# A change to a kernel

A Trainium2 kernel in raw Bass. Each change is traced through the code before it is run; then its result is given, and at the end why.

## The inputs

The reference program's inputs, by name, type and shape:

~~~text
x: float32 [3125, 128]
src: int32 [53125]
dst: int32 [53125]
edge_attr_32: float32 [53125, 32]
L0_gnn_Wq: float32 [128, 128]
L0_gnn_bq: float32 [128]
L0_gnn_Wk: float32 [128, 128]
L0_gnn_bk: float32 [128]
L0_gnn_Wv: float32 [128, 128]
L0_gnn_bv: float32 [128]
L0_gnn_We: float32 [32, 8]
L0_gnn_be: float32 [8]
L0_gnn_Wo: float32 [128, 128]
L0_gnn_bo: float32 [128]
L1_gnn_W: float32 [128, 128]
L1_gnn_b: float32 [128]
~~~

## The kernel

This version passes the check below. Parts that the changes do not touch are left out, as marked.

~~~python
from contextlib import ExitStack
import numpy as np
import concourse.bass as bass
from concourse import mybir
F32 = mybir.dt.float32
BF16 = mybir.dt.bfloat16
I32 = mybir.dt.int32
ALU = mybir.AluOpType
ACT = mybir.ActivationFunctionType
AX_X = mybir.AxisListType.X
P = 128
N = 3125
NT = 25
NPAD = NT * P
E = 53125
T = 13
GE = P * T
GROUPS = -(-E // GE)
H = 8
DH = 16
D = 128
EF = 32
C = H * (DH + 1)
HT = H * T
BIG = -1.0e30
EPS_LN = 1e-5
ATANH_MAX = 1.0 - 1e-5
SERIES_BELOW = 0.125
HI, LO = 50, 64
PCH = 5
CH = [(0, 4), (4, 8), (8, 12), (12, 13)]
NCH = len(CH)
TA = CH[2][1]
class Steps:
    def __init__(self, nc, eng, sem, base):
        self.nc, self.eng, self.sem, self.base, self.k = nc, eng, sem, base, 0
    def mark(self, ins):
        self.k += 1
        ins.then_inc(self.sem, 1)
    def sync(self):
        self.eng.wait_ge(self.sem, self.base + self.k)
    def then(self, ins):
        self.mark(ins)
        self.eng.wait_ge(self.sem, self.base + self.k)
    def check(self, total):
        assert self.k == total, (self.k, total)
def wait_apart(eng, sem, value, passed):
    if not isinstance(value, int):
        value = eng.to_reg(value)
    eng.wait_ge(*passed)
    eng.wait_ge(sem, value)
NA = 11
NB = 5
N1 = 13
SC = H + C + 1
TILES = GROUPS * T
NE = 14
NN = 2
NE1 = 1
NN1 = 13
def rsqrt(link, y, v, t):
    nc_v = link.nc.vector
    link.then(nc_v.tensor_scalar(y.bitcast(I32), v.bitcast(I32), 1, None, ALU.logical_shift_right))
    link.then(nc_v.tensor_scalar(y.bitcast(I32), y.bitcast(I32), -1.0, float(0x5F3759DF), ALU.mult, ALU.add))
    for _ in range(3):
        link.then(nc_v.tensor_tensor(t, y, y, ALU.mult))
        link.then(nc_v.scalar_tensor_tensor(out=t, in0=t, scalar=-0.5, in1=v, op0=ALU.mult, op1=ALU.mult))
        link.then(nc_v.scalar_tensor_tensor(out=y, in0=t, scalar=1.5, in1=y, op0=ALU.add, op1=ALU.mult))
def build(nc, x, src_t, dst_t, dst_before, dst_after, dst_first, attr, wqkv, bqkv, we, be, wo, bo, w1t, b1,
          ident_in, iota_in, imj_in, out):
    q_tab = nc.dram_tensor("q_tab", (NPAD, D), F32, kind="Internal").ap()
    kv_tab = nc.dram_tensor("kv_tab", (NPAD, 2 * D), F32, kind="Internal").ap()
    x2_tab = nc.dram_tensor("x2_tab", (NPAD, D + 1), F32, kind="Internal").ap()
    hs_tab = nc.dram_tensor("hs_tab", (NPAD, D), F32, kind="Internal").ap()
    dinv_tab = nc.dram_tensor("dinv_tab", (NPAD, 1), F32, kind="Internal").ap()
    od_tab = nc.dram_tensor("od_tab", (NPAD, 1), F32, kind="Internal").ap()
    state_tab = nc.dram_tensor("state_tab", (NPAD, SC), F32, kind="Internal").ap()
    sum_tab = nc.dram_tensor("sum_tab", (NPAD, D), F32, kind="Internal").ap()
    line_tab = nc.dram_tensor("line_tab", (2 * GROUPS, P), F32, kind="Internal").ap()
    with ExitStack() as ctx:
        def sb(name, shape, dt=F32):
            return ctx.enter_context(nc.sbuf_tensor(name, shape, dt))
        def pb(name, shape, dt=F32):
            return ctx.enter_context(nc.psum_tensor(name, shape, dt))
        def sem(name):
            return ctx.enter_context(nc.semaphore(name))
# ... lines 87 to 142 left out
        S = sb("S", [P, 2, T, P])
        ST = sb("ST", [P, 2, T, P])
# ... lines 145 to 160 left out
        R = sb("R", [P, 2, C + 1])
# ... lines 162 to 185 left out
        faults = sb("faults", [P, 1])
        faults_row = sb("faults_row", [1, P])
        orderly_i = sb("orderly_i", [1, 1], I32)
        e_query = kv[:, 0, 0, 0:D]
        e_kv = kv[:, 0, 1, :]
        e_old = kv[:, 0, 2, 0:SC]
        e_new = kv[:, 0, 3, 0:SC]
        e_prod = kv[:, 0, 4, 0:D]
        same_dst, same_src, far_dst, dst_rep, src_rep = [ST[:, 0, i, :] for i in range(5)]
        sc_rep = S[:, 0, 0:H, :]
        sc_seen = S[:, 1, 0:H, :]
        e_wv = wv[:, 0, :]
        e_attr = attr_s[0:EF, 0, 3, :]
        e_idx = sb("e_idx", [P, 2], I32)
        e_ids = sb("e_ids", [P, 2])
        e_sc = sb("e_sc", [P, H])
        e_max = sb("e_max", [P, H])
        e_exp = sb("e_exp", [P, 2, H])
        e_od = sb("e_od", [P, 2])
        ps_q = [pb(f"ps_q{i}", [P, 512]) for i in range(2)]
        ps_s = [pb(f"ps_s{i}", [P, 512]) for i in range(2)]
        ps_b = pb("ps_b", [P, 512])
        ps_r = pb("ps_r", [P, 512])
        ps_c = pb("ps_c", [P, 512])
        ps_f = pb("ps_f", [P, 512])
        p_bias = ps_c[:, 384:384 + HT]
        p_v1 = ps_b[0:H, 128:256]
        p_c1 = ps_b[:, 256:256 + H]
        p_v2 = ps_b[0:H, 288:416]
        p_c2 = ps_b[:, 416:416 + H]
        p_rc = ps_c[:, 0:C + 1]
        p_fb = ps_c[:, 256:256 + H]
        s_in = sem("s_in")
        s_w = sem("s_w")
        s_xin = [sem(f"s_xin{i}") for i in range(NT // PCH)]
        s_od_st = sem("s_od_st")
        s_line_st = sem("s_line_st")
        s_line = sem("s_line")
        s_pool0 = sem("s_pool0")
        s_dv0 = sem("s_dv0")
        s_reset = sem("s_reset")
        s_reset8 = sem("s_reset8")
        s_base = sem("s_base")
        s_part = sem("s_part")
        s_partT = sem("s_partT")
        s_partrow = sem("s_partrow")
        s_ber = sem("s_ber")
        s_zero = sem("s_zero")
        s_xn = sem("s_xn")
        s_xnT = sem("s_xnT")
        s_hT = sem("s_hT")
        s_qkvp = sem("s_qkvp")
        s_qkv = sem("s_qkv")
        s_tab = [sem(f"s_tab{i}") for i in range(2)]
        s_oh = sem("s_oh")
        s_hist = sem("s_hist")
        s_od = sem("s_od")
        s_idx = sem("s_idx")
        s_attr = [sem(f"s_attr{i}") for i in range(2)]
        s_qwin = [sem(f"s_qwin{i}") for i in range(2)]
        s_xwin = [sem(f"s_xwin{i}") for i in range(2)]
        s_kv = [[sem(f"s_kv{i}_{c}") for c in range(NCH)] for i in range(2)]
        s_S = sem("s_S")
        s_Sa = sem("s_Sa")
        s_Sab = sem("s_Sab")
        s_nloc = sem("s_nloc")
        s_stp = sem("s_stp")
        s_st = sem("s_st")
        s_qt = sem("s_qt")
        s_prod = sem("s_prod")
        s_bias = sem("s_bias")
        s_sc = sem("s_sc")
        s_v1 = sem("s_v1")
        s_v1T = sem("s_v1T")
        s_cf = sem("s_cf")
        s_cfT = sem("s_cfT")
        s_v2 = sem("s_v2")
        s_v2T = sem("s_v2T")
        s_cb = sem("s_cb")
        s_cbT = sem("s_cbT")
        s_dfac = sem("s_dfac")
        s_fac = sem("s_fac")
        s_facd = sem("s_facd")
        s_z = sem("s_z")
        s_p = sem("s_p")
        s_wv = sem("s_wv")
        s_agg = sem("s_agg")
        s_rc = sem("s_rc")
        s_R = sem("s_R")
        s_agn = sem("s_agn")
        s_agTp = sem("s_agTp")
        s_agT = sem("s_agT")
        s_o = sem("s_o")
        s_x2 = sem("s_x2")
        s_x2st = sem("s_x2st")
        s_xn2 = sem("s_xn2")
        s_xn2T = sem("s_xn2T")
        s_h2T = sem("s_h2T")
        s_h1 = sem("s_h1")
        s_nc = sem("s_nc")
        s_ln = sem("s_ln")
        s_dinv = sem("s_dinv")
        s_b1d = sem("s_b1d")
        s_hs = sem("s_hs")
        s_hsst = sem("s_hsst")
        s_dA = sem("s_dA")
        s_dB = sem("s_dB")
        s_dM = sem("s_dM")
        s_pad = sem("s_pad")
        s_x2l = [sem(f"s_x2l{i}") for i in range(NT // PCH)]
        s_odl = sem("s_odl")
        s_dvst = sem("s_dvst")
        s_odw = sem("s_odw")
        s_faults = sem("s_faults")
        s_faultsT = sem("s_faultsT")
        s_orderly = sem("s_orderly")
        s_idx1 = sem("s_idx1")
        s_xw1 = [sem(f"s_xw1{i}") for i in range(2)]
        s_g1 = [sem(f"s_g1{i}") for i in range(2)]
        s_S1 = sem("s_S1")
        s_agg1 = sem("s_agg1")
        s_R1 = sem("s_R1")
        s_ss1 = sem("s_ss1")
        s_zz1 = sem("s_zz1")
        s_norm1 = sem("s_norm1")
        s_th1 = sem("s_th1")
        s_y1 = sem("s_y1")
        s_yst = sem("s_yst")
        s_d1 = sem("s_d1")
        (s_e_blank, s_e_init, s_e_idx, s_e_attr, s_e_rep, s_e_repT, s_e_bias, s_e_sc, s_e_scT, s_e_z, s_e_exp, s_e_wv,
         s_e_sum, s_e_new, s_e_own) = (s_stp, s_st, s_qt, s_prod, s_bias, s_sc, s_v1, s_v1T, s_cf, s_cfT, s_v2, s_v2T,
                                       s_cb, s_cbT, s_dA)
        s_e_got = s_kv[0]
        s_e_put = s_attr
        (s_n_got, s_n_agn, s_n_agTp, s_n_agT, s_n_o, s_n_x2, s_n_put, s_n_own) = (
            s_xwin[0], s_agn, s_agTp, s_agT, s_o, s_x2, s_x2st, s_dB)
        (s_e_blank1, s_e_init1, s_e_idx1, s_e_put1, s_e_rep1, s_e_repT1, s_e_same1, s_e_sum1, s_e_new1, s_e_own1) = (
            s_dfac, s_fac, s_facd, s_z, s_p, s_wv, s_agg, s_agg1, s_rc, s_R1)
        s_e_got1 = s_g1
        (s_n_got1, s_n_z1, s_n_ss1, s_n_norm1, s_n_th1, s_n_y1, s_n_put1, s_n_own1) = (
            s_xw1[0], s_zz1, s_ss1, s_norm1, s_th1, s_y1, s_yst, s_d1)
        block = ctx.enter_context(nc.Block())
        def node_rows(tab):
            return tab.rearrange("(p n) d -> p n d", n=NT)
        turned = [ps_f, ps_c]
        def h1_of(i):
            bank = [ps_q[0], ps_q[1], ps_s[0], ps_s[1], ps_b, ps_r, turned[1]][i // 4]
            return bank[:, i % 4 * D:(i % 4 + 1) * D]
        def known(g):
            return isinstance(g, int)
        def orderly(eng, passed):
            wait_apart(eng, s_orderly, 1, passed)
            return eng.to_reg(eng.value_load(orderly_i[0:1, 0:1], min_val=0, max_val=1))
        @block.sync
        def _(sp):
            for c in range(NT // PCH):
                rows = slice(PCH * c, PCH * c + PCH)
                sp.dma_start(xt[:, rows, 0:D], node_rows(x)[:, rows, :]).then_inc(s_xin[c], 16)
            for dst, src in ((wqkv_s[:], wqkv), (bqkv_s[:], bqkv.partition_broadcast(P)), (ident[:], ident_in)):
                sp.dma_start(dst, src).then_inc(s_w, 16)
            for dst, src in ((iota[:], iota_in), (imj[:], imj_in),
                             (dst_i[:].rearrange("p g t -> p (g t)"), dst_t),
                             (src_i[:].rearrange("p g t -> p (g t)"), src_t),
                             (before_i[:], dst_before), (after_i[:], dst_after),
                             (first_i[:], dst_first.partition_broadcast(P)), (be_s[:], be), (wo_s[:], wo),
                             (bo_s[:], bo), (w1_s[:], w1t), (b1_s[:], b1.partition_broadcast(P))):
                sp.dma_start(dst, src).then_inc(s_in, 16)
            sp.wait_ge(s_pool0, 1)
            for k in range(4):
                sp.dma_start(we4[EF * k:EF * k + EF, H * k:H * k + H], we).then_inc(s_in, 16)
            for c in range(NT // PCH):
                sp.wait_ge(s_qkv, PCH * (c + 1))
                rows = slice(PCH * c, PCH * c + PCH)
                sp.dma_start(node_rows(q_tab)[:, rows, :], qkv[:, c % 2, :, 0:D]).then_inc(s_tab[c % 2], 16)
                sp.dma_start(node_rows(kv_tab)[:, rows, :], qkv[:, c % 2, :, D:3 * D]).then_inc(s_tab[c % 2], 16)
            sp.wait_ge(s_partrow, 2)
            sp.dma_start(line_tab, part_rows[:]).then_inc(s_line_st, 16)
            sp.wait_ge(s_line_st, 16)
            sp.dma_start(line[:], line_tab.partition_broadcast(H)).then_inc(s_line, 16)
            sp.wait_ge(s_base, 1)
            sp.wait_ge(s_tab[0], 32 * 3)
            sp.wait_ge(s_tab[1], 32 * 2)
            def base_of(g):
                return sp.value_load(base_i[0:1, g:g + 1] if known(g) else base_i[0:1, bass.ds(g, 1)],
                                     min_val=0, max_val=N - P)
            def load_edges(g, b):
                if not (known(g) and g < 2):
                    wait_apart(sp, s_bias, g - 1, (s_base, 1))
                sp.dma_start(attr_s[:, b, 0:3, :],
                             attr[bass.ds(g, 1), 0:3 * P, :].rearrange("o (k p) e -> p (o k) e", p=P)).then_inc(s_attr[b], 16)
                sp.dma_start(attr_s[0:EF, b, 3, :],
                             attr[bass.ds(g, 1), 3 * P:T * EF, :].rearrange("o p e -> p (o e)")).then_inc(s_attr[b], 16)
                w = base_of(g)
                if not (known(g) and g < 2):
                    wait_apart(sp, s_qt, NCH * (g - 1), (s_base, 1))
                sp.dma_start(qwin[:, b, :], q_tab[bass.ds(w, P), :]).then_inc(s_qwin[b], 16)
            def load_nodes(g, b):
                w = base_of(g)
                if not (known(g) and g < 2):
                    wait_apart(sp, s_x2, 2 * g - 2, (s_base, 1))
                sp.dma_start(xwin[:, b, 0:D], x[bass.ds(w, P), :]).then_inc(s_xwin[b], 16)
            def store_nodes(g, b):
                w = base_of(g)
                wait_apart(sp, s_x2, 2 * g + 2, (s_base, 1))
                if not (known(g) and g == 0):
                    wait_apart(sp, s_x2st, 16 * g, (s_base, 1))
                sp.dma_start(x2_tab[bass.ds(w, P), :], x2[:, b, :]).then_inc(s_x2st, 16)
            in_order = orderly(sp, (s_base, 1))
            with sp.If_eq(in_order, 1):
                load_edges(0, 0)
                load_edges(1, 1)
                load_nodes(0, 0)
                load_nodes(1, 1)
                sp.wait_ge(s_zero, 1)
                sp.dma_start(x2_tab[N:NPAD, :], zero_rows[:]).then_inc(s_pad, 16)
                with sp.Fori(1, GROUPS // 2) as n:
                    for b in range(2):
                        load_edges(2 * n + b, b)
                        store_nodes(2 * n + b - 2, b)
                        load_nodes(2 * n + b, b)
                store_nodes(GROUPS - 2, 0)
                sp.wait_ge(s_od, GROUPS)
                sp.dma_start(od_tab.rearrange("(h l) o -> h (l o)", l=LO), od_s[:]).then_inc(s_od_st, 16)
                sp.wait_ge(s_od_st, 16)
                sp.dma_start(od_t[:], od_tab.rearrange("(p n) o -> p (n o)", n=NT)).then_inc(s_odl, 16)
                store_nodes(GROUPS - 1, 1)
                sp.wait_ge(s_x2st, 16 * GROUPS)
                sp.wait_ge(s_pad, 16)
            with sp.Else():
                sp.wait_ge(s_e_blank, 3)
                for i in range(NT):
                    sp.dma_start(state_tab[P * i:P * i + P, :], e_new).then_inc(s_e_init, 16)
                sp.dma_start(od_tab.rearrange("(p n) o -> p (n o)", n=NT), od_t[:]).then_inc(s_e_init, 16)
                with sp.Fori(0, TILES) as k:
                    wait_apart(sp, s_e_idx, 2 * k + 2, (s_base, 1))
                    sp.dma_start(e_attr, attr.rearrange("g (t e) p -> (g t) e p", e=EF)[bass.ds(k, 1)]
                                 .rearrange("o e p -> e (o p)")).then_inc(s_e_attr, 16)
                sp.wait_ge(s_e_put[0], 16 * TILES)
                sp.wait_ge(s_e_put[1], 16 * TILES)
                with sp.Fori(0, NT) as n:
                    sp.dma_start(e_old, state_tab[bass.ds(n * P, P), :]).then_inc(s_n_got, 16)
                    sp.dma_start(e_kv[:, 0:D], x[bass.ds(n * P, P), :]).then_inc(s_n_got, 16)
                    wait_apart(sp, s_n_x2, 2 * n + 2, (s_base, 1))
                    sp.dma_start(x2_tab[bass.ds(n * P, P), :], x2[:, 0, :]).then_inc(s_n_put, 16)
                    wait_apart(sp, s_n_put, 16 * n + 16, (s_base, 1))
                sp.dma_start(od_t[:], od_tab.rearrange("(p n) o -> p (n o)", n=NT)).then_inc(s_odl, 16)
            for c in range(NT // PCH):
                rows = slice(PCH * c, PCH * c + PCH)
                sp.dma_start(xt[:, rows, :], node_rows(x2_tab)[:, rows, :]).then_inc(s_x2l[c], 16)
            sp.wait_ge(s_dinv, 1)
            sp.dma_start(dinv_tab.rearrange("(p n) o -> p (n o)", n=NT), dinv_t[:]).then_inc(s_dvst, 16)
            for c in range(NT // PCH):
                rows = slice(PCH * c, PCH * c + PCH)
                sp.wait_ge(s_hs, PCH * (c + 1))
                sp.dma_start(node_rows(hs_tab)[:, rows, :], hs_t[:, rows, :]).then_inc(s_hsst, 16)
            sp.wait_ge(s_dvst, 16)
            def load_window(g, b):
                w = base_of(g)
                if not (known(g) and g < 2):
                    wait_apart(sp, s_y1, g - 1, (s_base, 1))
                sp.dma_start(xwin[:, b, 0:D], x2_tab[bass.ds(w, P), 0:D]).then_inc(s_xw1[b], 16)
                sp.dma_start(xwin[:, b, D:D + 1], dinv_tab[bass.ds(w, P), :]).then_inc(s_xw1[b], 16)
            def store_out(g, b):
                w = base_of(g)
                wait_apart(sp, s_y1, g + 1, (s_base, 1))
                if not (known(g) and g == 0):
                    wait_apart(sp, s_yst, 16 * g, (s_base, 1))
                sp.dma_start(out[bass.ds(w, P), :], y_out[:, b, :]).then_inc(s_yst, 16)
            with sp.If_eq(in_order, 1):
                load_window(0, 0)
                load_window(1, 1)
                with sp.Fori(1, GROUPS // 2) as n:
                    for b in range(2):
# ... lines 459 to 468 left out
                def node_tile(n, rows=P):
                    sp.dma_start(e_old[:, 0:D], sum_tab[bass.ds(n * P, P), :]).then_inc(s_n_got1, 16)
                    sp.dma_start(xwin[:, 0, 0:D], x2_tab[bass.ds(n * P, P), 0:D]).then_inc(s_n_got1, 16)
                    sp.dma_start(xwin[:, 0, D:D + 1], dinv_tab[bass.ds(n * P, P), :]).then_inc(s_n_got1, 16)
                    wait_apart(sp, s_n_y1, n + 1, (s_base, 1))
                    sp.dma_start(out[bass.ds(n * P, rows), :], y_out[0:rows, 0, :]).then_inc(s_n_put1, 16)
                    wait_apart(sp, s_n_put1, 16 * n + 16, (s_base, 1))
# ... lines 476 to 479 left out
        def _(pool):
            nc.gpsimd.memset(we4[:], 0.0).then_inc(s_pool0, 1)
            pool.wait_ge(s_tab[0], 32 * 3)
            pool.wait_ge(s_tab[1], 32 * 2)
            def at(j):
                return bass.IndirectOffsetOnAxis(ap=e_idx[:, j:j + 1], axis=0)
            def gather(g, b):
                wait_apart(pool, s_idx, g + 1, (s_tab[0], 32 * 3))
                if not (known(g) and g < 2):
                    wait_apart(pool, s_wv, g - 1, (s_tab[0], 32 * 3))
                for c, (t0, t1) in enumerate(CH):
                    for t in range(t0, t1):
                        pool.indirect_dma_start(out=kv[:, b, t, :], out_offset=None, in_=kv_tab,
                                                in_offset=bass.IndirectOffsetOnAxis(ap=idx[:, b, t:t + 1], axis=0))\
                            .then_inc(s_kv[b][c], 16)
            in_order = orderly(pool, (s_tab[0], 32 * 3))
            with pool.If_eq(in_order, 1):
                gather(0, 0)
                gather(1, 1)
                with pool.Fori(1, GROUPS // 2) as n:
                    gather(2 * n, 0)
                    gather(2 * n + 1, 1)
            with pool.Else():
                pool.wait_ge(s_e_init, 16 * (NT + 1))
                with pool.Fori(0, TILES) as k:
                    wait_apart(pool, s_e_idx, 2 * k + 2, (s_tab[0], 32 * 3))
                    for i, (rows, tab, j) in enumerate(((e_query, q_tab, 0), (e_kv, kv_tab, 1), (e_old, state_tab, 0),
                                                        (e_od[:, 0:1], od_tab, 1))):
                        pool.indirect_dma_start(out=rows, out_offset=None, in_=tab, in_offset=at(j)).then_inc(s_e_got[i], 16)
                    wait_apart(pool, s_e_new, k + 1, (s_tab[0], 32 * 3))
                    pool.indirect_dma_start(out=state_tab, out_offset=at(0), in_=e_new, in_offset=None).then_inc(s_e_put[0], 16)
                    pool.indirect_dma_start(out=od_tab, out_offset=at(1), in_=e_od[:, 1:2], in_offset=None)\
                        .then_inc(s_e_put[1], 16)
            pool.wait_ge(s_hsst, 16 * (NT // PCH))
            def gather1(g, b):
                wait_apart(pool, s_idx1, g + 1, (s_tab[0], 32 * 3))
                if not (known(g) and g < 2):
                    wait_apart(pool, s_agg1, g - 1, (s_tab[0], 32 * 3))
                for t in range(T):
                    pool.indirect_dma_start(out=kv[:, b, t, 0:D], out_offset=None, in_=hs_tab,
                                            in_offset=bass.IndirectOffsetOnAxis(ap=idx[:, b, t:t + 1], axis=0))\
                        .then_inc(s_g1[b], 16)
            with pool.If_eq(in_order, 1):
                gather1(0, 0)
                gather1(1, 1)
                with pool.Fori(1, GROUPS // 2) as n:
                    gather1(2 * n, 0)
                    gather1(2 * n + 1, 1)
            with pool.Else():
                pool.wait_ge(s_e_init1, 16 * NT)
                with pool.Fori(0, TILES) as k:
                    wait_apart(pool, s_e_idx1, 2 * k + 2, (s_tab[0], 32 * 3))
                    pool.indirect_dma_start(out=e_kv[:, 0:D], out_offset=None, in_=hs_tab, in_offset=at(1)).then_inc(s_e_got1[0], 16)
                    pool.indirect_dma_start(out=e_old[:, 0:D], out_offset=None, in_=sum_tab, in_offset=at(0))\
                        .then_inc(s_e_got1[1], 16)
                    wait_apart(pool, s_e_new1, k + 1, (s_tab[0], 32 * 3))
                    pool.indirect_dma_start(out=sum_tab, out_offset=at(0), in_=e_new[:, 0:D], in_offset=None)\
                        .then_inc(s_e_put1, 16)
        @block.vector
        def _(dve):
            V = nc.vector
            pre = Steps(nc, dve, s_dv0, 0)
            pre.mark(V.memset(ones_row[:], 1.0))
            V.memset(zero_rows[:], 0.0).then_inc(s_zero, 1)
            pre.mark(V.memset(c1[:], BIG))
            pre.mark(V.memset(c2[:], BIG))
            pre.mark(V.memset(R[:], 0.0))
            pre.mark(V.memset(wv[:], 1.0))
            def set_idx(g, b, ready):
                V.tensor_copy(idx[:, b, :], src_i[:, g, :] if known(g) else
                              src_i[:, bass.ds(g, 1), :].rearrange("p g t -> p (g t)")).then_inc(ready, 1)
            def stats(st, arrived):
                for c in range(NT // PCH):
                    dve.wait_ge(arrived[c], 16)
                    for i in range(PCH * c, PCH * c + PCH):
                        st.mark(V.bn_stats(st6[:, i, :], xt[:, i, 0:D]))
                    if c:
                        for i in range(PCH * (c - 1), PCH * c):
                            st.mark(V.bn_aggr(mv[:, i, :], st6[:, i, :]))
                    st.sync()
                for i in range(NT - PCH, NT):
                    st.mark(V.bn_aggr(mv[:, i, :], st6[:, i, :]))
                st.sync()
            stats(pre, s_xin)
            pre.then(V.tensor_scalar(ve[:], mv[:, :, 1], EPS_LN, None, ALU.add))
            rsqrt(pre, rs_a[:], ve[:], rs_t[:])
            dve.wait_ge(s_w, 16 * 3)
            pre.mark(V.tensor_scalar(wqkv_s[:, 0:D], wqkv_s[:, 0:D], DH ** -0.5, None, ALU.mult))
            pre.then(V.tensor_scalar(bqkv_s[:, 0:D], bqkv_s[:, 0:D], DH ** -0.5, None, ALU.mult))
            def norm_tile(i):
                if i >= 4:
                    dve.wait_ge(s_xnT, i - 3)
                V.tensor_scalar(xn[:, i % 4, :], xt[:, i, 0:D], mv[:, i, 0:1], rs_a[:, i:i + 1],
                                ALU.subtract, ALU.mult).then_inc(s_xn, 1)
            def qkv_tile(i):
                c = i // PCH
                dve.wait_ge(s_qkvp, i + 1)
                if i % PCH == 0 and c >= 2:
                    dve.wait_ge(s_tab[c % 2], 32 * (c // 2))
                V.tensor_tensor(qkv[:, c % 2, i % PCH, :], ps_q[i % 2][:, 0:3 * D], bqkv_s[:],
                                ALU.add).then_inc(s_qkv, 1)
            for i in range(3):
                norm_tile(i)
            dve.wait_ge(s_in, 16 * 16)
            set_idx(0, 0, s_idx)
            set_idx(1, 1, s_idx)
            for i in range(3):
                norm_tile(i + 3)
                qkv_tile(i)
            GT3 = [P, GROUPS, T]
            pre.then(V.tensor_copy(first_f[:], first_i[:]))
            pre.then(V.tensor_scalar(base_f[:], first_f[:], float(N - P), None, ALU.min))
            V.tensor_copy(base_i[:], base_f[:]).then_inc(s_base, 1)
            pre.mark(V.memset(delta[:, 0:1], 0.0))
            pre.mark(V.tensor_tensor(delta[:, 1:], base_f[:, 1:], base_f[:, :-1], ALU.subtract))
            pre.mark(V.tensor_tensor(dloc[:], dst_i[:], base_f[:].unsqueeze(2).to_broadcast(GT3), ALU.subtract))
            pre.sync()
            pre.then(V.tensor_scalar(fwd_mask[:], dst_i[:], float(N), None, ALU.is_lt))
            c0, c1_, c2_, c3 = 0, GROUPS * (T - 1), GROUPS * T, 2 * GROUPS * T
            pre.mark(V.tensor_tensor(checks[:, c0:c1_].rearrange("p (g t) -> p g t", g=GROUPS),
                                     dst_i[:, :, 1:], dst_i[:, :, :-1], ALU.is_lt))
            pre.mark(V.tensor_tensor(checks[:, c1_:c2_], dst_i[:, :, 0], before_i[:], ALU.is_lt))
            pre.mark(V.scalar_tensor_tensor(out=checks[:, c2_:c3].rearrange("p (g t) -> p g t", g=GROUPS), in0=dloc[:],
                                            scalar=float(P - 1), in1=fwd_mask[:], op0=ALU.is_gt, op1=ALU.mult))
            pre.mark(V.tensor_scalar(checks[:, c3:c3 + GROUPS], delta[:], float(P), None, ALU.is_gt))
            pre.mark(V.tensor_scalar(checks[:, c3 + GROUPS:c3 + GROUPS + 1], base_f[:, 0:1], 0.0, None, ALU.is_gt))
            pre.then(V.tensor_scalar(checks[:, c3 + GROUPS + 1:], base_f[:, GROUPS - 1:], float(N - P), None, ALU.is_lt))
            V.tensor_reduce(faults[:], checks, AX_X, ALU.add).then_inc(s_faults, 1)
            for i in range(3, NT):
                if i + 3 < NT:
                    norm_tile(i + 3)
                qkv_tile(i)
                if i == 8:
                    dve.wait_ge(s_faultsT, 1)
                    pre.then(V.tensor_reduce(faults_row[:, 0:1], ps_b[0:1, 0:P], AX_X, ALU.add))
                    V.tensor_scalar(orderly_i[:], faults_row[:, 0:1], 0.5, None, ALU.is_lt).then_inc(s_orderly, 1)
            pre.mark(V.tensor_tensor(ofirst[:], first_f[:], base_f[:], ALU.subtract))
            pre.mark(V.tensor_tensor(part_reset[:, 0, :], dst_i[:, :, T - 1], before_i[:], ALU.not_equal))
            pre.mark(V.tensor_tensor(part_reset[:, 1, :], dst_i[:, :, 0], after_i[:], ALU.not_equal))
            pre.mark(V.tensor_tensor(fwd_reset[:, :, 1:], dst_i[:, :, 1:], dst_i[:, :, :-1], ALU.not_equal))
            pre.mark(V.memset(fwd_reset[:, :, 0:1], 1.0))
            pre.mark(V.tensor_tensor(bwd_reset[:, :, :-1], dst_i[:, :, 1:], dst_i[:, :, :-1], ALU.not_equal))
            pre.mark(V.memset(bwd_reset[:, :, T - 1:T], 1.0))
            pre.mark(V.tensor_tensor(fwd_mask[:], dst_i[:], before_i[:].unsqueeze(2).to_broadcast(GT3), ALU.not_equal))
            pre.then(V.tensor_tensor(bwd_mask[:], dst_i[:], after_i[:].unsqueeze(2).to_broadcast(GT3), ALU.not_equal))
            V.tensor_scalar(nloc[:], dloc[:], -1.0, None, ALU.mult).then_inc(s_nloc, 1)
            V.tensor_scalar(part_reset[:], part_reset[:], BIG, None, ALU.mult).then_inc(s_part, 1)
            V.tensor_scalar(fwd_reset[:], fwd_reset[:], BIG, None, ALU.mult).then_inc(s_reset, 1)
            V.tensor_scalar(bwd_reset[:], bwd_reset[:], BIG, None, ALU.mult).then_inc(s_reset, 1)
            pre.mark(V.tensor_scalar(fwd_mask[:], fwd_mask[:], BIG, None, ALU.mult))
            pre.then(V.tensor_scalar(bwd_mask[:], bwd_mask[:], BIG, None, ALU.mult))
            def col(tile, g):
                return tile[:, g:g + 1] if known(g) else tile[:, bass.ds(g, 1)]
            def col3(tile, g):
                return (tile[:, g:g + 1, :] if known(g) else tile[:, bass.ds(g, 1), :]).rearrange("p g t -> p (g t)")
            def one_hots(g, b, used, ready, t0=0):
                if not (known(g) and g < 2):
                    dve.wait_ge(used, g - 1)
                V.tensor_scalar(shift[:, b, :], imj[:], col(delta, g), None, ALU.is_equal).then_inc(ready, 1)
                V.tensor_tensor(S[:, b, t0:T, :], col3(dloc, g)[:, t0:T].unsqueeze(2).to_broadcast([P, T - t0, P]),
                                iota[:].unsqueeze(1).to_broadcast([P, T - t0, P]), ALU.is_equal).then_inc(ready, 1)
            one_hots(0, 0, None, s_S, TA)
            dve.wait_ge(s_partT, 1)
            V.tensor_copy(part_rows[0:GROUPS, :], ps_b[0:GROUPS, 0:P]).then_inc(s_partrow, 1)
            V.tensor_copy(part_rows[GROUPS:, :], ps_b[GROUPS:2 * GROUPS, 0:P][:, ::-1]).then_inc(s_partrow, 1)
            pre.mark(V.tensor_copy(rep_hi[:], iota[:, 0:LO].unsqueeze(2).to_broadcast([P, LO, T])))
            pre.then(V.tensor_scalar(part_i, src_i[:], 6, None, ALU.logical_shift_right))
            pre.then(V.tensor_copy(hi_f[:], part_i))
            pre.then(V.tensor_scalar(part_i, src_i[:], LO - 1, None, ALU.bitwise_and))
            pre.then(V.tensor_copy(lo_f[:], part_i))
            pre.mark(V.memset(od_s[:], 0.0))
            dve.wait_ge(s_reset8, 2 * H)
            dve.wait_ge(s_line, 16)
            def source_one_hots(g, b):
                if not (known(g) and g < 2):
                    dve.wait_ge(s_hist, g - 1)
                for oh, part, m in ((oh_hi, hi_f, HI), (oh_lo, lo_f, LO)):
                    V.tensor_tensor(oh[:, b], col3(part, g).unsqueeze(1).to_broadcast([P, m, T]),
                                    rep_hi[:, 0:m, :], ALU.is_equal).then_inc(s_oh, 1)
            def add_counts(g):
                dve.wait_ge(s_hist, g + 1)
                if not (known(g) and g == 0):
                    dve.wait_ge(s_od, g)
                V.tensor_tensor(od_s[:], od_s[:], ps_f[0:HI, 3 * D:3 * D + LO], ALU.add).then_inc(s_od, 1)
            def flat(tile):
                return tile[:].rearrange("p h t -> p (h t)")
            def reset8(tile, g):
                return (tile[:, g:g + 1] if known(g) else tile[:, bass.ds(g, 1)]).rearrange("p g h t -> p (g h t)")
            def lines(g):
                return (line[:, g:g + 1, :] if known(g) else line[:, bass.ds(g, 1), :]).rearrange("p g t -> p (g t)")
            def mask8(tile, g):
                return col3(tile, g).unsqueeze(1).to_broadcast([P, H, T])
            def scores(g, b, st):
                def product(c):
                    t0, t1 = CH[c]
                    w = t1 - t0
                    dve.wait_ge(s_kv[b][c], 16 * w * ((g - b) // 2 + 1) if known(g) else (g + (2 - b)) * (8 * w))
                    dve.wait_ge(s_qt, NCH * g + c + 1)
                    if c >= 2:
                        st.sync()
                    V.tensor_tensor(prod[:, c % 2, 0:w, :], kv[:, b, t0:t1, 0:D],
                                    ps_q[c % 2][:, 0:w * D].rearrange("p (t d) -> p t d", d=D), ALU.mult).then_inc(s_prod, 1)
                def per_head(c):
                    t0, t1 = CH[c]
                    dve.wait_ge(s_prod, NCH * g + c + 1)
                    st.mark(V.tensor_reduce(sc[:, :, t0:t1].rearrange("p h t -> p t h"),
                                            prod[:, c % 2, 0:t1 - t0, :].rearrange("p t (h d) -> p t h d", d=DH),
                                            AX_X, ALU.add))
                product(0)
                for c in range(NCH):
                    if c + 1 < NCH:
                        product(c + 1)
                    per_head(c)
                st.sync()
                dve.wait_ge(s_bias, g + 1)
                V.tensor_tensor(sc[:], sc[:], p_bias.rearrange("p (t h) -> p h t", h=H), ALU.add).then_inc(s_sc, 1)
                dve.wait_ge(s_sc, g + 1)
                V.tensor_tensor_scan(out=flat(f1), data0=reset8(fwd_reset8, g), data1=flat(sc), initial=BIG,
                                     op0=ALU.add, op1=ALU.max).then_inc(s_v1, 1)
            def scan_partitions(g, b, st):
                dve.wait_ge(s_v1T, g + 1)
                if not (known(g) and g < 2):
                    dve.wait_ge(s_cfT, g - 1)
                st.mark(V.tensor_copy(c1[:, b, 0:1], c1[:, 1 - b, P:P + 1]))
                V.tensor_tensor_scan(out=c1[:, b, 1:P + 1], data0=lines(g), data1=p_v1, initial=c1[:, 1 - b, P:P + 1],
                                     op0=ALU.add, op1=ALU.max).then_inc(s_cf, 1)
            def backward(g, b, st):
                dve.wait_ge(s_cfT, g + 1)
                st.then(V.tensor_tensor(tmp8[:], mask8(fwd_mask, g), p_c1.unsqueeze(2).to_broadcast([P, H, T]), ALU.add))
                st.then(V.tensor_tensor(f2[:], f1[:], tmp8[:], ALU.max))
                V.tensor_tensor_scan(out=flat(bx)[:, ::-1], data0=reset8(bwd_reset8, g), data1=flat(f2)[:, ::-1],
                                     initial=BIG, op0=ALU.add, op1=ALU.max).then_inc(s_v2, 1)
            def scan_partitions_back(g, b, st):
                if not (known(g) and g == 0):
                    dve.wait_ge(s_rc, g)
                st.mark(V.tensor_scalar(isf[:], iota[0:H, :], col(ofirst[0:H], g), None, ALU.is_equal))
                dve.wait_ge(s_v2T, g + 1)
                V.tensor_tensor_scan(out=c2[:, 0:P][:, ::-1], data0=lines(g + GROUPS), data1=p_v2[:, ::-1],
                                     initial=BIG, op0=ALU.add, op1=ALU.max).then_inc(s_cb, 1)
                dve.wait_ge(s_cb, g + 1)
                st.then(V.tensor_tensor(dfac[:], c1[:, b, 0:1], c2[:, 0:1], ALU.subtract))
                V.tensor_scalar(dfac[:], dfac[:], 0.0, None, ALU.min).then_inc(s_dfac, 1)
            def shifted(g, b, st):
                dve.wait_ge(s_cbT, g + 1)
                st.then(V.tensor_tensor(tmp8[:], mask8(bwd_mask, g), p_c2.unsqueeze(2).to_broadcast([P, H, T]), ALU.add))
                st.then(V.tensor_tensor(tmp8[:], bx[:], tmp8[:], ALU.max))
                V.tensor_tensor(z[:], sc[:], tmp8[:], ALU.subtract).then_inc(s_z, 1)
                dve.wait_ge(s_fac, g + 1)
                V.scalar_tensor_tensor(out=facd[:], in0=ident[0:H, 0:H], scalar=fac[:], in1=ident[0:H, 0:H],
                                       op0=ALU.mult, op1=ALU.subtract).then_inc(s_facd, 1)
            def weigh(g, b):
                dve.wait_ge(s_p, g + 1)
                w4 = wv[:, :, 0:C].rearrange("p t (h e) -> p t h e", e=DH + 1)
                V.tensor_tensor(w4[:, :, :, 0:DH], kv[:, b, :, D:2 * D].rearrange("p t (h d) -> p t h d", d=DH),
                                w4[:, :, :, DH:DH + 1].to_broadcast([P, T, H, DH]), ALU.mult).then_inc(s_wv, 1)
            def combine(g, b, st):
                dve.wait_ge(s_rc, g + 1)
                st.mark(V.tensor_scalar(fb[:], p_fb, 1.0, None, ALU.add))
                st.then(V.tensor_copy(R[:, b, C:C + 1], p_rc[:, C:C + 1]))
                st.then(V.tensor_tensor(R[:, b, 0:C].rearrange("p (h e) -> p h e", h=H),
                                        p_rc[:, 0:C].rearrange("p (h e) -> p h e", h=H),
                                        fb[:].unsqueeze(2).to_broadcast([P, H, DH + 1]), ALU.mult))
                V.tensor_tensor(R[:, b, :], R[:, b, :], ps_r[:, 0:C + 1], ALU.add).then_inc(s_R, 1)
                dve.wait_ge(s_R, g + 1)
                r3 = R[:, b, 0:C].rearrange("p (h e) -> p h e", h=H)
                st.then(V.tensor_scalar(rden[:].unsqueeze(2), r3[:, :, DH:DH + 1], 1e-10, None, ALU.add))
                st.then(V.reciprocal(rden[:], rden[:]))
                V.tensor_tensor(agn[:].rearrange("p (h d) -> p h d", h=H), r3[:, :, 0:DH],
                                rden[:].unsqueeze(2).to_broadcast([P, H, DH]), ALU.mult).then_inc(s_agn, 1)
            def new_rows(g, b):
                dve.wait_ge(s_o, g + 1)
                dve.wait_ge(s_xwin[b], 16 * ((g - b) // 2 + 1) if known(g) else (g + (2 - b)) * 8)
                if not (known(g) and g < 2):
                    dve.wait_ge(s_x2st, 16 * (g - 1))
                V.tensor_tensor(x2[:, b, 0:D], ps_f[:, D:2 * D], xwin[:, b, 0:D], ALU.add).then_inc(s_x2, 1)
                V.tensor_copy(x2[:, b, D:D + 1], R[:, b, C:C + 1]).then_inc(s_x2, 1)
            def square_norm(i):
                dve.wait_ge(s_xn2, i + 1)
                M_.mark(V.scalar_tensor_tensor(out=hsq[:, i % 2, :], in0=xn[:, i % 4, :], scalar=0.0, in1=xn[:, i % 4, :],
                                               op0=ALU.max, op1=ALU.mult, accum_out=ss_t[:, i:i + 1]))
            def step(g, b, edges=True, nodes=True, more=True, far=True):
                A = Steps(nc, dve, s_dA, NA * g)
                B = Steps(nc, dve, s_dB, NB * (g - 1))
# ... lines 763 to 767 left out
                if edges:
                    scan_partitions(g, b, A)
                    if more:
                        one_hots(g + 1, 1 - b, s_rc, s_S, TA)
                    if more:
                        source_one_hots(g + 1, 1 - b)
# ... lines 774 to 785 left out
            def tile_ids(k, st, idx_ready, rep_ready):
                V.tensor_copy(e_idx[:, 0:1], dst_i[:].rearrange("p g t -> p (g t)")[:, bass.ds(k, 1)]).then_inc(idx_ready, 1)
                V.tensor_copy(e_idx[:, 1:2], src_i[:].rearrange("p g t -> p (g t)")[:, bass.ds(k, 1)]).then_inc(idx_ready, 1)
                dve.wait_ge(idx_ready, 2 * k + 2)
                st.then(V.tensor_copy(e_ids[:], e_idx[:]))
                V.tensor_scalar(dst_rep, iota[:], 0.0, e_ids[:, 0:1], ALU.mult, ALU.add).then_inc(rep_ready, 1)
                V.tensor_scalar(src_rep, iota[:], 0.0, e_ids[:, 1:2], ALU.mult, ALU.add).then_inc(rep_ready, 1)
# ... lines 793 to 830 left out
            def node_tile(n):
                st = Steps(nc, dve, s_n_own, NN * n)
                dve.wait_ge(s_n_got, 32 * n + 32)
                old3 = e_old[:, H:H + C].rearrange("p (h e) -> p h e", h=H)
                st.then(V.tensor_scalar(rden[:].unsqueeze(2), old3[:, :, DH:DH + 1], 1e-10, None, ALU.add))
                st.then(V.reciprocal(rden[:], rden[:]))
                V.tensor_tensor(agn[:].rearrange("p (h d) -> p h d", h=H), old3[:, :, 0:DH],
                                rden[:].unsqueeze(2).to_broadcast([P, H, DH]), ALU.mult).then_inc(s_n_agn, 1)
                dve.wait_ge(s_n_o, n + 1)
                V.tensor_tensor(x2[:, 0, 0:D], ps_f[:, D:2 * D], e_kv[:, 0:D], ALU.add).then_inc(s_n_x2, 1)
                V.tensor_copy(x2[:, 0, D:D + 1], e_old[:, H + C:SC]).then_inc(s_n_x2, 1)
                st.check(NN)
            def edge_tile1(k):
                st = Steps(nc, dve, s_e_own1, NE1 * k)
                tile_ids(k, st, s_e_idx1, s_e_rep1)
                dve.wait_ge(s_e_repT1, k + 1)
                V.tensor_scalar(same_dst, ps_s[0][:, 0:P], e_ids[:, 0:1], None, ALU.is_equal).then_inc(s_e_same1, 1)
                for s_got in s_e_got1:
                    dve.wait_ge(s_got, 16 * k + 16)
                dve.wait_ge(s_e_sum1, k + 1)
                V.tensor_tensor(e_new[:, 0:D], e_old[:, 0:D], ps_r[:, 0:D], ALU.add).then_inc(s_e_new1, 1)
                dve.wait_ge(s_e_put1, 16 * k + 16)
# ... lines 853 to 891 left out
            M_ = Steps(nc, dve, s_dM, 0)
# ... lines 893 to 923 left out
            M_.then(V.scalar_tensor_tensor(out=t_, in0=lnv[:], scalar=-0.5, in1=ser, op0=ALU.mult, op1=ALU.add))
            M_.then(V.scalar_tensor_tensor(out=t_, in0=nc_, scalar=SERIES_BELOW, in1=t_, op0=ALU.is_lt, op1=ALU.mult))
            M_.then(V.scalar_tensor_tensor(out=at_, in0=lnv[:], scalar=0.5, in1=t_, op0=ALU.mult, op1=ALU.add))
            M_.then(V.tensor_tensor(a_, at_, y_, ALU.mult))
            M_.then(V.tensor_tensor(a_, a_, y2[:, 1, :], ALU.mult))
            dve.wait_ge(s_h1, NT)
            for i in range(NT):
                dve.wait_ge(s_b1d, i + 1)
                V.scalar_tensor_tensor(out=hs_t[:, i, :], in0=h1_of(i), scalar=a_[:, i:i + 1], in1=b1d[:, i % 2, :],
                                       op0=ALU.mult, op1=ALU.add).then_inc(s_hs, 1)
            V.memset(R[:, 1, :], 0.0).then_inc(s_R1, 1)
            v_, y_, t_, a_ = [sm1[:, i:i + 1] for i in range(4)]
            def out_rows(g, b, more=True):
                st = Steps(nc, dve, s_d1, N1 * g)
                dve.wait_ge(s_agg1, g + 1)
                V.tensor_copy(R[:, b, 0:D], [ps_r, ps_c][b][:, 0:D]).then_inc(s_R1, 1)
                dve.wait_ge(s_R1, g + 2)
                dve.wait_ge(s_xw1[b], 32 * ((g - b) // 2 + 1) if known(g) else (g + (2 - b)) * 16)
                V.tensor_scalar(agn[:], R[:, b, 0:D], xwin[:, b, D:D + 1], None, ALU.mult).then_inc(s_zz1, 1)
                if more:
                    one_hots(g + 2, b, s_agg1, s_S1)
                    dve.wait_ge(s_g1[b], 16 * T * ((g - b) // 2 + 1) if known(g) else (g + (2 - b)) * (8 * T))
                    set_idx(g + 2, b, s_idx1)
# ... lines 947 to 974 left out
        def _(act):
            A = nc.scalar
# ... lines 977 to 984 left out
            def one_hots(g, b, chunks):
                if 0 in chunks and not (known(g) and g < 2):
                    act.wait_ge(s_agg, g - 1)
                for c in chunks:
                    t0, t1 = CH[c]
                    for t in range(t0, t1):
                        A.activation(S[:, b, t, :], iota[:], ACT.Abs, bias=nloc[:, g, t:t + 1] if known(g) else
                                     nloc[:, bass.ds(g, 1), t:t + 1].rearrange("p g t -> p (g t)")).then_inc(s_Sab, 1)
                    act.wait_ge(s_Sab, TA * g + t1)
                    A.activation(S[:, b, t0:t1, :], S[:, b, t0:t1, :], ACT.Relu, bias=1.0, scale=-1.0).then_inc(s_Sa, 1)
            def turn_copies(g, b, chunks):
                if 0 in chunks and not (known(g) and g < 2):
                    act.wait_ge(s_qt, NCH * (g - 1))
                for c in chunks:
                    t0, t1 = CH[c]
                    w = (t1 - t0) * P
                    act.wait_ge(s_stp, NCH * g + c + 1)
                    A.copy(ST[:, b, t0:t1, :].rearrange("p t e -> p (t e)"), ps_s[c % 2][:, 0:w]).then_inc(s_st, 1)
            def agg_copy(g):
                act.wait_ge(s_agTp, g + 1)
                if not (known(g) and g == 0):
                    act.wait_ge(s_o, g)
                A.copy(agT[:], ps_f[:, 0:D]).then_inc(s_agT, 1)
            def edge_part(g, b):
                act.wait_ge(s_dfac, g + 1)
                A.activation(fac[:], dfac[:], ACT.Exp).then_inc(s_fac, 1)
                act.wait_ge(s_z, g + 1)
                if not (known(g) and g == 0):
                    act.wait_ge(s_agg, g)
                A.activation(wv[:, :, 0:C].rearrange("p t (h e) -> p h t e", e=DH + 1)[:, :, :, DH], z[:], ACT.Exp)\
                    .then_inc(s_p, 1)
            def step(g, b, nodes=True, more=True):
                if more:
                    one_hots(g + 1, 1 - b, (0, 1))
                    turn_copies(g + 1, 1 - b, (0,))
                if nodes:
                    agg_copy(g - 1)
                if more:
                    one_hots(g + 1, 1 - b, (2,))
                    turn_copies(g + 1, 1 - b, (1,))
                edge_part(g, b)
                if more:
                    turn_copies(g + 1, 1 - b, (2, 3))
# ... lines 1028 to 1062 left out
            def norm_part(g):
                act.wait_ge(s_zz1, g + 1)
                A.activation(hsq[:, 0, :], agn[:], ACT.Square, accum_out=ss[:]).then_inc(s_ss1, 1)
                act.wait_ge(s_norm1, g + 1)
                A.activation(th[:], nrm[:], ACT.Tanh).then_inc(s_th1, 1)
# ... lines 1068 to 1080 left out
        def _(pe):
            M = nc.tensor
            pe.wait_ge(s_w, 16 * 3)
            def turn_tile(i):
                pe.wait_ge(s_xn, i + 1)
                if i >= 2:
                    pe.wait_ge(s_hT, i - 1)
                M.transpose(ps_s[i % 2][:, 0:D], xn[:, i % 4, :], ident[:]).then_inc(s_xnT, 1)
# ... lines 1089 to 1102 left out
            def turn(g, b, chunks):
                for c in chunks:
                    t0, t1 = CH[c]
                    if t1 <= TA:
                        pe.wait_ge(s_Sa, (NCH - 1) * g + c + 1)
                    else:
                        pe.wait_ge(s_S, 2 * g + 2)
                    if not (known(g) and g == 0 and c < 2):
                        pe.wait_ge(s_st, NCH * g + c - 1)
                    for t in range(t0, t1):
                        mm = M.transpose(ps_s[c % 2][:, (t - t0) * P:(t - t0 + 1) * P], S[:, b, t, :], ident[:])
                    mm.then_inc(s_stp, 1)
            def bias(g, b, parts):
                if 0 in parts:
                    if not (known(g) and g == 0):
                        pe.wait_ge(s_sc, g)
                    M.matmul(p_bias, ones_row[:], be_r[:].rearrange("p t h -> p (t h)"), start=True, stop=False)
                    pe.wait_ge(s_attr[b], 32 * ((g - b) // 2 + 1) if known(g) else (g + (2 - b)) * 16)
                for k in parts:
                    r, w = (P, 4 * H) if k < 3 else (EF, H)
                    mm = M.matmul(p_bias[:, 4 * H * k:4 * H * k + w], attr_s[0:r, b, k, :], we4[0:r, 0:w],
                                  start=False, stop=k == 3)
                if 3 in parts:
                    mm.then_inc(s_bias, 1)
            def query(g, b, chunks):
                if 0 in chunks:
                    pe.wait_ge(s_qwin[b], 16 * ((g - b) // 2 + 1) if known(g) else (g + (2 - b)) * 8)
                for c in chunks:
                    t0, t1 = CH[c]
                    pe.wait_ge(s_st, NCH * g + c + 1)
                    if not (known(g) and g == 0 and c < 2):
                        pe.wait_ge(s_prod, NCH * g + c - 1)
                    for t in range(t0, t1):
                        mm = M.matmul(ps_q[c % 2][:, (t - t0) * D:(t - t0 + 1) * D], ST[:, b, t, :], qwin[:, b, :],
                                      start=True, stop=True)
                    mm.then_inc(s_qt, 1)
            def window_sums(g, b, bias_read=True):
                pe.wait_ge(s_wv, g + 1)
                for t in range(T):
                    mm = M.matmul(ps_r[:, 0:C + 1], S[:, b, t, :], wv[:, t, :], start=(t == 0), stop=(t == T - 1))
                mm.then_inc(s_agg, 1)
                if not (known(g) and g == 0):
                    pe.wait_ge(s_R, g)
                if bias_read:
                    pe.wait_ge(s_sc, g + 2)
                M.matmul(p_rc, shift[:, b, :], R[:, 1 - b, :], start=True, stop=True)
                pe.wait_ge(s_facd, g + 1)
                M.matmul(p_fb, isf[:], facd[:], start=True, stop=True).then_inc(s_rc, 1)
            def step(g, b, edges=True, nodes=True, more=True):
                if edges:
# ... lines 1153 to 1226 left out
            def turn_node(i):
                pe.wait_ge(s_xn2, i + 1)
                if i >= 2:
                    pe.wait_ge(s_h2T, i - 1)
                M.transpose(turned[i % 2][:, 0:D], xn[:, i % 4, :], ident[:]).then_inc(s_xn2T, 1)
# ... lines 1232 to 1237 left out
            def sums(g, b):
                pe.wait_ge(s_S1, 2 * g + 2)
                pe.wait_ge(s_g1[b], 16 * T * ((g - b) // 2 + 1) if known(g) else (g + (2 - b)) * (8 * T))
                bank = [ps_r, ps_c][b]
                for t in range(T):
                    M.matmul(bank[:, 0:D], S[:, b, t, :], kv[:, b, t, 0:D], start=(t == 0), stop=False)
                pe.wait_ge(s_R1, g + 1)
                M.matmul(bank[:, 0:D], shift[:, b, :], R[:, 1 - b, 0:D], start=False, stop=True).then_inc(s_agg1, 1)
            with pe.If_eq(in_order, 1):
                sums(0, 0)
# ... lines 1248 to 1258 left out
def kernel(**inputs):
# ... lines 1260 to 1262 left out
    def filled(v, rows, value=0):
        full = np.full((rows,) + v.shape[1:], value, v.dtype)
        full[:len(v)] = v
        return full
    def lanes(v):
        return v.reshape(GROUPS, P, T).transpose(1, 0, 2)
# ... lines 1269 to 1271 left out
    before = np.concatenate([np.full(1, -1, np.int32), runs[:-1, T - 1]]).reshape(GROUPS, P).T
    after = np.concatenate([runs[1:, 0], np.full(1, -1, np.int32)]).reshape(GROUPS, P).T
# ... lines 1274 to 1291 left out
    aps = {k: nc.dram_tensor(f"in_{k}", v.shape, mybir.dt.from_np(v.dtype), kind="ExternalInput").ap()
           for k, v in ins.items()}
    out = nc.dram_tensor("out", (N, D), F32, kind="ExternalOutput").ap()
# ... lines 1295 to 1298 left out
~~~

## The check

Each version is built for the chip and then run in the instruction-level simulator with its race detector on. The run must end, and the outputs must be finite and agree with the reference within bounds. A version can fail by a data race, a semaphore race, a deadlock, NaN or inf, wrong values, a read of memory that it has not written, or a refusal by the build. The simulator fills memory that was never written with NaN and refuses most reads of bytes that still belong to an earlier tile.

## Change 1, to the kernel above

~~~diff
--- before.py
+++ after.py
@@ -320,7 +320,7 @@
         (s_n_got, s_n_agn, s_n_agTp, s_n_agT, s_n_o, s_n_x2, s_n_put, s_n_own) = (
             s_xwin[0], s_agn, s_agTp, s_agT, s_o, s_x2, s_x2st, s_dB)
         (s_e_blank1, s_e_init1, s_e_idx1, s_e_put1, s_e_rep1, s_e_repT1, s_e_same1, s_e_sum1, s_e_new1, s_e_own1) = (
-            s_dfac, s_fac, s_facd, s_z, s_p, s_wv, s_agg, s_agg1, s_rc, s_R1)
+            s_dfac, s_fac, s_facd, s_z, s_p, s_wv, s_agg, s_agg1, s_rc, s_R)
         s_e_got1 = s_g1
         (s_n_got1, s_n_z1, s_n_ss1, s_n_norm1, s_n_th1, s_n_y1, s_n_put1, s_n_own1) = (
             s_xw1[0], s_zz1, s_ss1, s_norm1, s_th1, s_y1, s_yst, s_d1)
@@ -612,7 +612,7 @@
                 if i == 8:
                     dve.wait_ge(s_faultsT, 1)
                     pre.then(V.tensor_reduce(faults_row[:, 0:1], ps_b[0:1, 0:P], AX_X, ALU.add))
-                    V.tensor_scalar(orderly_i[:], faults_row[:, 0:1], 0.5, None, ALU.is_lt).then_inc(s_orderly, 1)
+                    V.tensor_scalar(orderly_i[:], faults_row[:, 0:1], -1.0, None, ALU.is_lt).then_inc(s_orderly, 1)
             pre.mark(V.tensor_tensor(ofirst[:], first_f[:], base_f[:], ALU.subtract))
             pre.mark(V.tensor_tensor(part_reset[:, 0, :], dst_i[:, :, T - 1], before_i[:], ALU.not_equal))
             pre.mark(V.tensor_tensor(part_reset[:, 1, :], dst_i[:, :, 0], after_i[:], ALU.not_equal))
~~~

### Trace

1. Hunk one: in the alias tuple, `s_e_own1` becomes `s_R` instead of `s_R1`. Hunk two: the threshold of the `is_lt` that writes `orderly_i` goes from 0.5 to -1.0. Shapes and buffers keep their sizes, and no instruction is added.

2. Hunk two. `faults` is a `tensor_reduce` add over `checks`, which holds comparison results and one product of them, so each entry is 0 or 1. `faults_row[:, 0:1]` sums 128 such totals and is at least 0. The test `x < -1.0` therefore gives 0 for any input. `orderly_i` is written as 0 and `s_orderly` still rises to 1. `min_val=0, max_val=1` admits 0. Every visible `If_eq(in_order, 1)` now takes `Else`, so the fallback carries the whole result.

3. Can the fallback's own-step counter work on `s_R`? `edge_tile1(k)` builds `Steps(nc, dve, s_e_own1, NE1 * k)` with NE1 = 1. Its one visible `then` is in `tile_ids`, the copy into `e_ids`. At k=0 the wait is for 1, at k=200 for 201, at k=415 for 416. The counter must start at 0. The visible increment of `s_R` is in `combine`, which belongs to the ordered step and is not reached. `s_R` is absent from the other alias tuples. Each wait is met only by its own copy.

4. Under the old name, `V.memset(R[:, 1, :], 0.0).then_inc(s_R1, 1)` runs on both paths before the second layer. At k=0 the counter already stood at 1, so the wait for 1 could pass before `e_ids` landed. The Trainium skill states that VectorE's pipeline drain does not make a same-engine read-after-write safe, so that was a real hole. Hunk one removes the collision.

5. Do other aliases start above zero? The first-layer set (`s_stp`, `s_st`, `s_qt`, `s_prod`, `s_bias`, and on to `s_dA`) is incremented in the ordered helpers. The second set (`s_dfac`, `s_fac`, `s_facd`, `s_z`, `s_p`, `s_wv`, `s_agg`, `s_agg1`, `s_rc`) shares no name with the first, and `s_dA` and `s_dB` are not reused there. The common `one_hots(0, 0, None, s_S, TA)` raises `s_S`, which no alias takes.

6. Does that common call corrupt an overlay? It writes `S[:, 0, 12:13, :]`; `sc_rep` is `S[:, 0, 0:8, :]` and `sc_seen` lies in `S[:, 1]`. They are disjoint.

7. First-layer DMA counts. SP issues 25 stores of `e_new` and one of `od_t`; Pool waits 16*26 = 416. GROUPS = 32 and TILES = 416, so SP waits 6656 on each `s_e_put`, matching one scatter each per k. The skill says that only the full DMA count means all data landed, and these waits use full counts.

8. Node tiles: two loads per n on `s_n_got`, and DVE waits 32n+32: 32, 416 at n=12, 800 at n=24. SP waits for each store before the next loads. All 25*128 = 3200 rows of `x2_tab` are written, including those that `zero_rows` pads on the ordered path; `s_pad` is waited on only there. `node_tile` makes two `then` calls, equal to NN.

9. Second layer, k=0 then 1: Pool waits `s_e_idx1` 2k+2, gathers, waits `s_e_new1` k+1, and scatters. DVE waits `s_e_put1` 16k+16 before the next tile overwrites `e_idx`. So the read of `sum_tab` at k=1 follows the landed scatter of k=0. Repeated destinations in one scatter keep one writer's data; the `same_dst` matrix before the sum is consistent with duplicates carrying equal totals, though the matmul is left out.

10. The bodies of `edge_tile` and `node_tile1`, the initialisation of `sum_tab` and the PE and ACT fallback branches are left out; their 14 and 13 steps cannot be counted here.

11. Weighing: the ordered path is switched off, yet the fallback is written as a complete algorithm, and its visible counters and table writes balance. The riskiest new access is the read of `e_ids` by `dst_rep`; it is closed by `st.then` on an `s_R` that begins at 0. No printed line yields a fault, so the forecast is a pass, with the remaining risk in the unseen fallback bodies.

Verdict before the run: it passes the check (chance of passing: 77 in 100).

### Result

The version passed the check.

## Why change 1 passed

A near version failed with a data race:

~~~text
RaceCondition: Single-core race (core 0)
READ(e_ids) without proper synchronization with prior op WRITE(e_ids) which is DVE instruction #10459, but this READ is only synchronized with DVE instructions through #10458.
Prior Instruction I-2964 : DVE TensorCopy wait:S[s_facd]>=R[DVE_tmp_2961] out=[dt.float32@e_ids_set:[[2, 128], [1, 2]]] in=[dt.int32@e_idx_set:[[2, 128], [1, 2]]]  update:S[s_R1]++1
[cut]
~~~

From that version to this one:

~~~diff
--- before.py
+++ after.py
@@ -321,5 +321,5 @@
             s_xwin[0], s_agn, s_agTp, s_agT, s_o, s_x2, s_x2st, s_dB)
         (s_e_blank1, s_e_init1, s_e_idx1, s_e_put1, s_e_rep1, s_e_repT1, s_e_same1, s_e_sum1, s_e_new1, s_e_own1) = (
-            s_dfac, s_fac, s_facd, s_z, s_p, s_wv, s_agg, s_agg1, s_rc, s_R1)
+            s_dfac, s_fac, s_facd, s_z, s_p, s_wv, s_agg, s_agg1, s_rc, s_R)
         s_e_got1 = s_g1
         (s_n_got1, s_n_z1, s_n_ss1, s_n_norm1, s_n_th1, s_n_y1, s_n_put1, s_n_own1) = (
~~~

The threshold of -1.0 makes `orderly_i` 0, because a sum of 0/1 checks is never below -1. Every visible branch on `in_order` therefore takes the fallback. The easiest place for it to break is `tile_ids`: `st.then(V.tensor_copy(e_ids[:], e_idx[:]))` is followed directly by two instructions that use `e_ids` as a scalar operand.

That `then` waits for `base + 1`, which is k+1 in `edge_tile1`. This protects the read only if the semaphore is at k beforehand. `V.memset(R[:, 1, :], 0.0).then_inc(s_R1, 1)` runs on both paths, so `s_R1` would already stand at k+1 and the wait would pass at once. `s_R` is raised, among the printed lines, only in `combine`, which is not reached; it starts at 0, so each wait needs its own copy.

The near version kept `s_R1`. Its message names that copy, with `update:S[s_R1]++1`, and a read synchronized only through #10458 instead of #10459: one instruction short, that instruction being the copy itself. The reader is not named; likely it is the `dst_rep` or `src_rep` instruction.

The counting rule comes from the code. That a VectorE read of what VectorE just wrote needs synchronization comes from the Trainium skill and, for this pair, the message. The unmodified kernel has the same `s_R1` alias, but with threshold 0.5 its test input evidently never entered this branch; no run shows it there.

The trace in hindsight. The forecast was right. Step 4 decided it, with step 3: the memset puts `s_R1` one ahead, and `s_R` starts at 0. The near version's message, one instruction short on the `s_R1` copy, confirms step 4. Recounts agree: 32 groups, 416 tiles, 16*26 = 416, 16*416 = 6656, and node waits of 32, 416 and 800. Step 10 left the bodies of `edge_tile` and `node_tile1`, the start of `sum_tab` and the PE and ACT branches open, and step 9 inferred the handling of duplicates from `same_dst`; the pass settles these for this input in the simulator, not on a chip.

To carry over. When a change makes a dormant branch run with reused semaphores, check for each alias that no instruction common to both paths has already raised it, since one extra count lets a base-plus-count wait pass before its own producer.
